# A change to a kernel

A Trainium2 kernel in raw Bass. Each change is traced through the code before it is run; then its result is given, and at the end why.

## The inputs

From the reference program:

~~~python
kernel_name = 'mk_perceiver_d1_seqx_r4_b6d09a'
~~~

The reference program's inputs, by name, type and shape:

~~~text
x: float32 [1, 128, 512]
ctx_2048: float32 [1, 12544, 512]
L0_xattn_Wq: float32 [512, 2048]
L0_xattn_Wk: float32 [512, 2048]
L0_xattn_Wv: float32 [512, 2048]
L0_xattn_Wo: float32 [2048, 512]
L0_attn_log_decay: float32 [16]
L0_attn_Wq: float32 [512, 512]
L0_attn_Wk: float32 [512, 512]
L0_attn_Wv: float32 [512, 512]
L0_attn_Wo: float32 [512, 512]
L0_attn_Wg1: float32 [512, 32]
L0_attn_Wg2: float32 [32, 512]
L0_attn_norm_w: float32 [512]
L0_ffn_w1: float32 [2048, 512]
L0_ffn_b1: float32 [2048]
L0_ffn_ln_g: float32 [2048]
L0_ffn_ln_b: float32 [2048]
L0_ffn_w2: float32 [512, 2048]
L0_ffn_b2: float32 [512]
~~~

## The kernel

This version passes the check below. Parts that the changes do not touch are left out, as marked.

~~~python
from contextlib import ExitStack
import concourse.bass as bass
from concourse import mybir
P = 128
D = 512
KC = D // P
H = 16
HD = 128
SKV = 12544
CT = 2
CW = CT * P
NCH = SKV // CW
CHW = KC * CW + CT * D
PW = CHW // H
QW = 4 * PW
F = 2048
AH = 16
AHD = D // AH
WP = 16
EPS = 1e-5
NP = H // 2
WIN = 3
RING = 4
BLK = 2 * P
SLOT = 2 * 7 * BLK
LAG = 2
CTX_SCALE = 4.0
Q_SCALE = 16.0
P_SCALE = 2.0 ** 14
EXP_SCALE = float(HD) ** -0.5 / (CTX_SCALE * Q_SCALE)
MAGIC = 1.5 * 2.0 ** 23
LOWEST = -3.0e38
ALU = mybir.AluOpType
ACT = mybir.ActivationFunctionType
# ... lines 35 to 37 left out
AX = mybir.AxisListType
def make_steps():
    steps = []
    for r in range(-1, NCH // WIN + 1):
        for e in range(NP):
            a = r * WIN + e * WIN // NP
            lo, hi = max(a, 0), min(a + WIN, NCH)
            if lo < hi:
                steps.append((e, lo, hi - lo))
    return steps
STEPS = make_steps()
NS = len(STEPS)
def user(c, last):
    of = [k for k, (_, a, w) in enumerate(STEPS) if a <= c < a + w]
    return of[-1] if last else of[0]
def make_splits():
    at = [-1 if c == 0 else user(c, False) - 2 if c < RING else user(c - RING, True) + 1 for c in range(NCH)]
    assert all(b - a >= 2 for a, b in zip(at, at[1:])) and all(user(c, False) - at[c] >= 2 for c in range(1, NCH))
    return at
SPLIT_AT = make_splits()
def ring_slot(c):
    return (c + 3) % RING
def window(k):
    _, a, w = STEPS[k]
    slots = sorted(ring_slot(c) for c in range(a, a + w))
    if slots == [0, 1, 3]:
        return slots, ((0, 1, 2), (3, 1, 1))
    if slots == [0, 2, 3]:
        return slots, ((0, 1, 1), (2, 1, 2))
    return slots, ((slots[0], slots[-1] - slots[0] if w == 2 else 1, w),)
def block_in(k, slot):
    _, a, w = STEPS[k]
    return next(c for c in range(a, a + w) if ring_slot(c) == slot)
def perceiver_layer(nc, x_d, ctx_d, qk_d, vo_d, aw_d, wg1_d, wg2_d, w12_d, ld_d, normw_d, b1_d,
                    lng_d, lnb_d, b2_d, ident_d, diff_d, mask_d, out_d):
    es = ExitStack()
    with es:
        def sb(name, cols, dt=F32):
            return es.enter_context(nc.sbuf_tensor(name, [P, cols], dt))
        def pb(name, cols):
            return es.enter_context(nc.psum_tensor(name, [P, cols], F32))
        def sem(name):
            return es.enter_context(nc.semaphore(name))
        tern_d = nc.dram_tensor("tern_d", [2 * WP, P, D], BF16, kind="Internal").ap()
        TRW = 7 * BLK * RING
        QSW = 7 * BLK
# ... lines 84 to 110 left out
        SL = 2 * D
        un, ut, ot = prob[:, 0:2 * D], prob[:, 2 * D:4 * D], prob[:, 4 * D:4 * D + 2 * P]
        VO = TRW + 3 * QSW
        AQ = VO + 4 * SL
# ... lines 115 to 130 left out
        def acc_of(h):
            at = (h + 4) % H * D
            return acc[:, at:at + D]
        def qk_slot(i):
            return (acc[:, 0:2 * D], wst[:, :], acc[:, 6 * D:8 * D])[i % 3]
        def q32(ii):
            return prob[:, 0:8 * BLK] if ii == 1 else acc[:, 2 * D:6 * D]
# ... lines 138 to 141 left out
        GROUP = 4
        def slot(k, n=1):
            return acc[:, k * D:(k + n) * D]
        def h_rows_t(n):
            return prob[:, n * D // 2:(n + 1) * D // 2].bitcast(BF16)
        def t_moving(k, run, lo, blk, c):
            first, stride, n = run
            at = first * SLOT + ((lo * 7 + blk) * 2 + c) * P
            if n == 1:
                return bulk16[:, at:at + P]
            return bulk16[:, at:at + n * stride * SLOT].rearrange("p (n s) -> p n s", s=stride * SLOT)[:, :, 0:P]
        def t_part(c, lo):
            at = ring_slot(c) * SLOT + lo * 7 * BLK
            return bulk16[:, at:at + 7 * BLK]
        def whole_slot(ring, c):
            return ring[:, ring_slot(c) * SLOT:(ring_slot(c) + 1) * SLOT]
        def q_part(e, lo, blk=0, n=1):
            at = 2 * TRW + ((e * 2 + lo) * 7 + blk) * BLK
            return bulk16[:, at:at + n * BLK]
        def n_part(c, lo, blk):
            at = ring_slot(c) * SLOT + (lo * 7 + blk) * BLK
            return nring16[:, at:at + BLK]
# ... lines 164 to 171 left out
        def h_turned(n):
            return (ps_t, ps_s)[n // 2][:, (n % 2) * D:(n % 2) * D + D // 2].bitcast(BF16)
        def cols(k):
            return STEPS[k][2] * P
        def bank_a(k):
            return ps_s[:, D:D + cols(k)]
        def bank_e(k):
            return ps_s[:, D - cols(k):D]
        def bank_b(k):
            return ps_t[:, D - cols(k):D]
        def bank_d(k):
            return ps_t[:, D:D + cols(k)]
        def row_of(g):
            return (ps_w, ps_v)[g][:, D - BLK:D + BLK]
        def heads_of(k):
            return 2 * STEPS[k][0], 2 * STEPS[k][0] + 1
        def visit(k):
            return sum(e == STEPS[k][0] for e, _, _ in STEPS[:k])
        def alphas(k):
            return sum(visit(i) > 0 for i in range(k + 1))
        Q_ORDER = [h for k in range(NP) for h in heads_of(k)]
        ABS_AT, QUANT_AT = 10, 50
# ... lines 194 to 303 left out
        def prep_at(k):
            return next((c for c in range(NCH) if SPLIT_AT[c] == k), None)
        def turned(engine, c):
            engine.wait_ge(in_nt[c % 2], 16 * (c // 2 + 1))
        def p_at(k, g, lo=0, blk=0):
            return (8 * WIN * P if g else 0) + (lo * (4, 3)[g] + blk) * cols(k)
        def pt_at(k):
            return (k % 2) * 2 * 7 * WIN * P
        def pp_part(k, lo, blk, n=1):
            at = p_at(k, blk // GROUP, lo, blk % GROUP)
            return pp[:, at:at + n * cols(k)]
        def prob_part(k, blk, n=1):
            return prob[:, (blk + 1) * cols(k):(blk + 1 + n) * cols(k)]
        def prob_of(k, g):
            return prob_part(k, (V21, V12)[g], 2)
        def scores_of(k, g):
            n = cols(k)
            return (ps_s, ps_t)[g][:, D - n:D + n]
        def nmax_of(k, g, before=0):
            at = (visit(k) - before) % 2 * H + heads_of(k)[g]
            return nmax[:, at:at + 1]
        def q_piece(i):
            at = 0 if i % 2 else 2 * BLK
            return q32(i // 2)[:, at:at + 2 * BLK]
        def q_blocks(ii):
            return q32(ii)[:, BLK:8 * BLK]
        @block.sync
        def _(sp):
            def load_qk(g):
                if g >= 3:
                    sp.wait_ge(qk_mm, g - 2)
                sp.dma_start(qk_slot(g), qk_d[Q_ORDER[g]]).then_inc(in_qk[g % 3], 16)
            def load_ctx(c):
                if c:
                    sp.wait_ge(ctx_lo, 3 * c)
                for n, blk in enumerate((B11, B12, B21, B22)):
                    sp.dma_start(stage[:, blk * BLK:(blk + 1) * BLK].rearrange("p (c n) -> p c n", c=2),
                                 ctx_d[4 * c + n // 2].rearrange("p (c h n) -> p c h n", c=2, h=2)[:, :, n % 2]).then_inc(in_ctx, 16)
            def turn_n(c):
                sp.wait_ge(ctx_lo, 3 * (c + 1))
                if c >= RING:
                    sp.wait_ge(v4_done, user(c - RING, True) + 1)
                sp.dma_start_transpose(whole_slot(nring16, c).rearrange("p (t q) -> p t q", q=P),
                                       whole_slot(bulk16, c)).then_inc(in_nt[c % 2], 16)
            def turn_p(k, g):
                sp.wait_ge(lo_done, 5 * k + (2, 5)[g])
                if k >= LAG:
                    sp.wait_ge(v4_done, k - 1)
                at, n = p_at(k, g), (8, 6)[g] * cols(k)
                to = pt_at(k) + at
                sp.dma_start_transpose(pt[:, to:to + n].rearrange("p (t q) -> p t q", q=P), pp[:, at:at + n]).then_inc(in_pt[g], 16)
# ... lines 355 to 364 left out
            def load_w(n):
                if n >= 2 * WP + 2:
                    sp.wait_ge(w_quant, n - 2 * WP - 1)
                elif n >= 2:
                    sp.wait_ge(w_abs, n - 1)
                sp.dma_start(wst[:, (n % 2) * D:(n % 2 + 1) * D], w12_d[n % (2 * WP)]).then_inc(in_w[n % 2], 16)
            def store_w(n):
                sp.wait_ge(w_quant, n + 1)
                sp.dma_start(tern_d[n], wter[:, (n % 2) * D:(n % 2 + 1) * D]).then_inc(out_w[n % 2], 16)
            def load_vo(f):
                if f >= 4:
                    sp.wait_ge(out_mm, f - 3)
                sp.dma_start(ring_vo[:, (f % 4) * SL:(f % 4 + 1) * SL], vo_d[Q_ORDER[f]]).then_inc(in_vo[f % 4], 16)
# ... lines 378 to 432 left out
            def rsqrt_guess(n, out, var, w):
                pool.wait_ge(lnx, n)
                nc.gpsimd.tensor_tensor(out, var, mhalf[:, 0:w], ALU.pow).then_inc(lna, 1)
            rsqrt_guess(1, st[:, 9:10], st[:, 8:9], 1)
            def piece(t, n):
                return t[:, n * BLK:(n + 1) * BLK]
            sums_t = [0]
            def sum_t(j, at=None):
                pool.wait_ge(in_ctx, 64 * (j + 1))
                if at is not None:
                    pool.wait_ge(s2_done, at + 1)
                for dst, a, b in ((T1, B12, B11), (T2, B22, T1), (T3, B22, B12), (T4, B21, T2)):
                    nc.gpsimd.tensor_tensor(piece(stage, dst), piece(stage, a), piece(stage, b),
                                            ALU.subtract).then_inc(t_sum, 1)
                    sums_t[0] += 1
                    pool.wait_ge(t_sum, sums_t[0])
            totals = [0]
            def sums(k):
                if not visit(k):
                    return
                pool.wait_ge(al_done, alphas(k))
                h = heads_of(k)[0]
                total = lsum[:, h:h + 2]
                for b, op in ((alpha, ALU.mult), (rsum, ALU.add)):
                    nc.gpsimd.tensor_tensor(total, total, b[:, h:h + 2], op).then_inc(l_done, 1)
                    totals[0] += 1
                    pool.wait_ge(l_done, totals[0])
# ... lines 460 to 476 left out
        def _(act):
            act.wait_ge(ytp, 1)
            nc.scalar.activation(xt[:, :], ps_t[:, 0:D], ACT.Copy).then_inc(ytc, 1)
            def q_copy(ii):
                act.wait_ge(q_mm, ii + 1)
                if ii:
                    act.wait_ge(qk_mm, 2 * ii)
                nc.scalar.activation(qt[:, :], ps_c[:, BLK:2 * BLK], ACT.Copy).then_inc(q_cp, 1)
            def q_out(ii):
                act.wait_ge(qk_mm, 2 * ii + 1)
                if ii >= 2:
                    act.wait_ge(q_lo, ii)
                nc.scalar.activation(q_piece(2 * ii), ps_u[:, :], ACT.Copy, scale=Q_SCALE).then_inc(q_even, 1)
            def q_hi_part(ii):
                act.wait_ge(q_sum, 4 * (ii + 1))
                nc.scalar.activation(q_part(STEPS[ii][0], 0, 0, 7), q_blocks(ii), ACT.Copy).then_inc(q_hi, 1)
            def split_hi(k):
                c = prep_at(k)
                if c is None:
                    return
                act.wait_ge(t_sum, 4 * (c + 1))
                if c >= RING:
                    turned(act, c - RING)
                nc.scalar.activation(t_part(c, 0), stage[:, 0:7 * BLK], ACT.Copy, scale=CTX_SCALE).then_inc(ctx_hi, 1)
            def exp_head(k, g):
                h = heads_of(k)[g]
                act.wait_ge(nm_done[g], k + 1)
                if k:
                    act.wait_ge(lo_done, 5 * k)
                    act.wait_ge(p_sum, 4 * k)
                if visit(k) > 1:
                    act.wait_ge(l_done, 2 * alphas(k - NP))
                total = rsum[:, h:h + 1] if visit(k) else lsum[:, h:h + 1]
                nc.scalar.activation(prob_of(k, g), scores_of(k, g), ACT.Exp, bias=nmax_of(k, g), scale=EXP_SCALE,
                                     accum_out=total).then_inc(exp_done[g], 1)
            def hi_part(k, blk, n, sums):
                g = blk // GROUP
                for e in range(2):
                    act.wait_ge(exp_done[e], k + 1)
                act.wait_ge(p_sum, 4 * k + sums)
                if k:
                    act.wait_ge(in_pt[g], 16 * k)
                nc.scalar.activation(pp_part(k, 0, blk, n), prob_part(k, blk, n), ACT.Copy, scale=P_SCALE).then_inc(hi_done, 1)
            def value_a(k):
                act.wait_ge(v1_done, k + 1)
                if k:
                    act.wait_ge(acc_done[0], k)
                nc.scalar.activation(val_b, val_a, ACT.Copy).then_inc(va_copied, 1)
            def value_e_u(k):
                act.wait_ge(v5_done, k + 1)
                act.wait_ge(d_done, min(k + 1 + LAG, NS))
                nc.scalar.activation(part_e[:, 0:BLK], val_e, ACT.Copy).then_inc(ve_copied, 1)
                act.wait_ge(v6_done, k + 1)
                if k:
                    act.wait_ge(ve_done, k)
                nc.scalar.activation(part_v[:, :], val_b, ACT.Copy).then_inc(vu_copied, 1)
            def step(k):
                ii = k + 2
                act.wait_ge(s1_done, k + 1)
                nc.scalar.activation(bank_b(k), bank_a(k), ACT.Copy).then_inc(a_copied, 1)
                act.wait_ge(s5_done, k + 1)
                if k > LAG:
                    act.wait_ge(vd_done, k - LAG)
                nc.scalar.activation(part_e[:, 0:cols(k)], bank_e(k), ACT.Copy).then_inc(e_copied, 1)
                act.wait_ge(s6_done, k + 1)
                nc.scalar.activation(part_u[:, 0:cols(k)], bank_b(k), ACT.Copy).then_inc(u_copied, 1)
                if ii < NP:
                    q_copy(ii)
                if 0 <= k - ABS_AT < 2 * WP:
                    n = k - ABS_AT
                    piece = wst[:, (n % 2) * D:(n % 2 + 1) * D]
                    act.wait_ge(in_w[n % 2], 16 * (n // 2 + 1))
                    nc.scalar.activation(piece, piece, ACT.Abs, accum_out=wabs[:, n:n + 1]).then_inc(w_abs, 1)
                if ii < NP:
                    q_out(ii)
                exp_head(k, 0)
                if k >= LAG:
                    value_a(k - LAG)
                exp_head(k, 1)
                if k >= LAG:
                    value_e_u(k - LAG)
                hi_part(k, V22, 3, 0)
                hi_part(k, S1, 1, 1)
                hi_part(k, S3, 1, 2)
                hi_part(k, S2, 1, 3)
                hi_part(k, S4, 1, 4)
                if visit(k):
                    for g, h in enumerate(heads_of(k)):
                        last = nc.scalar.activation(alpha[:, h:h + 1], nmax_of(k, g, 1), ACT.Exp, bias=nmax_of(k, g), scale=-1.0)
                    last.then_inc(al_done, 1)
                if ii < NP:
                    q_hi_part(ii)
                split_hi(k + 1)
# ... lines 570 to 610 left out
            def h_tanh(n):
                act.wait_ge(h_done, n + 1)
                nc.scalar.activation(slot(8 + n), slot(n), ACT.Tanh, scale=0.5).then_inc(h_exp, 1)
# ... lines 614 to 628 left out
        def _(v):
            chain = [0]
            def link(ins):
                chain[0] += 1
                ins.then_inc(dve, 1)
                v.wait_ge(dve, chain[0])
            guesses = [0]
            def refine(r, var, tmp):
                guesses[0] += 1
                v.wait_ge(lna, guesses[0])
                if var.shape[1] == 1:
                    link(nc.vector.scalar_tensor_tensor(tmp, r, var, r, ALU.mult, ALU.mult))
                else:
                    link(nc.vector.tensor_tensor(tmp, r, r, ALU.mult))
                    link(nc.vector.tensor_tensor(tmp, tmp, var, ALU.mult))
                link(nc.vector.tensor_scalar(tmp, tmp, -0.5, 1.5, ALU.mult, ALU.add))
                link(nc.vector.tensor_tensor(r, r, tmp, ALU.mult))
            def layer_norm(src, dst):
                link(nc.vector.bn_stats(st[:, 0:6], src))
                link(nc.vector.bn_aggr(st[:, 6:8], st[:, 0:6]))
                nc.vector.tensor_scalar(st[:, 8:9], st[:, 7:8], EPS, None, ALU.add).then_inc(lnx, 1)
                refine(st[:, 9:10], st[:, 8:9], st[:, 10:11])
                nc.vector.tensor_scalar(dst, src, st[:, 6:7], st[:, 9:10], ALU.subtract, ALU.mult).then_inc(ydone, 1)
# ... lines 652 to 654 left out
            def q_out(ii):
                v.wait_ge(qk_mm, 2 * ii + 2)
                if ii >= 2:
                    v.wait_ge(q_lo, ii)
                nc.vector.tensor_scalar(q_piece(2 * ii + 1), ps_a[:, :], Q_SCALE, None, ALU.mult).then_inc(q_odd, 1)
            def q_four_sums(ii):
                v.wait_ge(q_even, ii + 1)
                v.wait_ge(q_odd, ii + 1)
                a21, a22, a11, a12, s1, s2, s3, s4 = (q32(ii)[:, n * BLK:(n + 1) * BLK]
                                                      for n in (0, 1 + A22, 1 + A11, 1 + A12, 1 + S1, 1 + S2, 1 + S3, 1 + S4))
                nc.vector.tensor_tensor(s1, a21, a22, ALU.add).then_inc(q_sum, 1)
                nc.vector.tensor_tensor(s3, a11, a21, ALU.subtract).then_inc(q_sum, 1)
                v.wait_ge(q_sum, 4 * ii + 1)
                nc.vector.tensor_tensor(s2, s1, a11, ALU.subtract).then_inc(q_sum, 1)
                v.wait_ge(q_sum, 4 * ii + 3)
                nc.vector.tensor_tensor(s4, a12, s2, ALU.subtract).then_inc(q_sum, 1)
            def q_lo_part(ii):
                v.wait_ge(q_hi, ii + 1)
                nc.vector.tensor_tensor(q_part(STEPS[ii][0], 1, 0, 7), q_blocks(ii), q_part(STEPS[ii][0], 0, 0, 7),
                                        ALU.subtract).then_inc(q_lo, 1)
            PIECES = ((0, 3), (3, 2), (5, 2))
            def split_lo(k, n):
                c = prep_at(k)
                if c is None:
                    return
                at, m = PIECES[n][0] * BLK, PIECES[n][1] * BLK
                v.wait_ge(ctx_hi, c + 1)
                nc.vector.scalar_tensor_tensor(t_part(c, 1)[:, at:at + m], stage[:, at:at + m], CTX_SCALE,
                                               t_part(c, 0)[:, at:at + m], ALU.mult, ALU.subtract).then_inc(ctx_lo, 1)
            maxima = [0]
            def add_and_max(k, g):
                dst, a, b, done = ((bank_e(k), bank_e(k), part_u, e_done), (bank_d(k), bank_b(k), part_e, d_done))[g]
                if g == 0:
                    v.wait_ge(mx_done, maxima[0])
                nc.vector.tensor_tensor_reduce(dst, a, b[:, 0:cols(k)], 1.0, (mx[:, 0:1], LOWEST)[g], ALU.add, ALU.max,
                                               accum_out=mx[:, 2 + g:3 + g]).then_inc(done, 1)
            def max_head(k, g):
                nc.vector.reduce_max(mx[:, g:g + 1], (bank_a, bank_b)[g](k), AX.X).then_inc(mx_done, 1)
                maxima[0] += 1
            def nm_head(k, g):
                v.wait_ge((e_done, d_done)[g], k + 1)
                if g:
                    v.wait_ge(mx_done, maxima[0])
                    link(nc.vector.tensor_tensor(mx[:, 3:4], mx[:, 1:2], mx[:, 3:4], ALU.max))
                whole = mx[:, 2 + g:3 + g]
                if visit(k):
                    nc.vector.scalar_tensor_tensor(nmax_of(k, g), whole, -EXP_SCALE, nmax_of(k, g, 1), ALU.mult,
                                                   ALU.min).then_inc(nm_done[g], 1)
                else:
                    nc.vector.tensor_scalar(nmax_of(k, g), whole, -EXP_SCALE, None, ALU.mult).then_inc(nm_done[g], 1)
# ... lines 705 to 718 left out
            def lo_part(k, blk, n, place):
                v.wait_ge(hi_done, 5 * k + place)
                nc.vector.scalar_tensor_tensor(pp_part(k, 1, blk, n), prob_part(k, blk, n), P_SCALE, pp_part(k, 0, blk, n),
                                               ALU.mult, ALU.subtract).then_inc(lo_done, 1)
            def add_values(k, g):
                if k < 0:
                    return
                h = heads_of(k)[g]
                v.wait_ge((v4_done, ve_done)[g], k + 1)
                if visit(k):
                    nc.vector.scalar_tensor_tensor(acc_of(h), acc_of(h), alpha[:, h:h + 1], row_of(g), ALU.mult,
                                                   ALU.add).then_inc(acc_done[g], 1)
                else:
                    nc.vector.tensor_copy(acc_of(h), row_of(g)).then_inc(acc_done[g], 1)
            def value_sum_d(k):
                v.wait_ge(v7_done, k + 1)
                v.wait_ge(ve_copied, k + 1)
                if k:
                    v.wait_ge(acc_done[0], k)
                nc.vector.tensor_tensor(val_d, val_b, part_e[:, 0:BLK], ALU.subtract).then_inc(vd_done, 1)
            def value_sum_e(k):
                v.wait_ge(v3_done, k + 1)
                v.wait_ge(vu_copied, k + 1)
                nc.vector.tensor_tensor(val_e, part_v[:, :], val_e, ALU.subtract).then_inc(ve_done, 1)
# ... lines 743 to 758 left out
            def step(k):
                if k:
                    split_lo(k, 0)
                v.wait_ge(s2_done, k + 1)
                max_head(k, 0)
                v.wait_ge(s7_done, k + 1)
                v.wait_ge(e_copied, k + 1)
                add_and_max(k, 1)
                v.wait_ge(s3_done, k + 1)
                v.wait_ge(u_copied, k + 1)
                add_and_max(k, 0)
                nm_head(k, 0)
                v.wait_ge(s4_done, k + 1)
                max_head(k, 1)
                nm_head(k, 1)
                if k + 2 < NP:
                    q_out(k + 2)
                    q_four_sums(k + 2)
                if k == ABS_AT + 2 * WP + 1:
                    v.wait_ge(w_abs, 2 * WP)
                    nc.vector.tensor_reduce(wsc[:, 0:2], wabs[:, :].rearrange("p (m n) -> p m n", m=2), AX.X,
                                            ALU.add).then_inc(w_sum, 1)
                if k == QUANT_AT - 1:
                    v.wait_ge(w_all, 1)
                    link(nc.vector.tensor_scalar(wsc[:, 6:8], wsc[:, 2:4], 1.0 / (F * D), 1e-5, ALU.mult, ALU.max))
                    link(nc.vector.reciprocal(wsc[:, 4:6], wsc[:, 6:8]))
                prob_sum(k, 0)
                split_lo(k, 1)
                quant(k, 0)
                for n in range(1, 4):
                    prob_sum(k, n)
                split_lo(k, 2)
                quant(k, 1)
                if k >= LAG:
                    value_sum_d(k - LAG)
                lo_part(k, V22, 3, 1)
                lo_part(k, S1, 1, 2)
                lo_part(k, S3, 1, 3)
                lo_part(k, S2, 1, 4)
                lo_part(k, S4, 1, 5)
                if k + 2 < NP:
                    q_lo_part(k + 2)
                if k == NP - 2:
                    v.wait_ge(q_lo, NP)
                if k >= LAG:
                    value_sum_e(k - LAG)
                add_values(k - LAG, 1)
                add_values(k - LAG, 0)
                quant(k, 2)
            q_out(0)
# ... lines 809 to 818 left out
            def norm_head(f):
                h = Q_ORDER[f]
                if f == 0:
                    v.wait_ge(l_done, 2 * alphas(NS - 1))
                for g in range(2):
                    v.wait_ge(acc_done[g], NS - LAG if f < 2 else NS)
                nc.vector.reciprocal(rl[:, f % 2:f % 2 + 1], lsum[:, h:h + 1]).then_inc(rl_done, 1)
                v.wait_ge(rl_done, f + 1)
                if f >= 2:
                    v.wait_ge(ut_mm, f - 1)
                nc.vector.tensor_scalar(un[:, (f % 2) * D:(f % 2 + 1) * D], acc_of(h), rl[:, f % 2:f % 2 + 1],
                                        1.0 / (P_SCALE * CTX_SCALE), ALU.mult, ALU.mult).then_inc(un_done, 1)
            def o_copy(f):
                v.wait_ge(o_mm, f + 1)
                if f >= 2:
                    v.wait_ge(out_mm, f - 1)
                nc.vector.tensor_copy(ot[:, (f % 2) * P:(f % 2 + 1) * P], ps_t[:, (f % 2) * D:(f % 2) * D + P]).then_inc(o_cp, 1)
# ... lines 836 to 841 left out
            add_values(NS - 2, 0)
            value_sum_d(NS - 1)
            value_sum_e(NS - 1)
            add_values(NS - 1, 1)
            add_values(NS - 1, 0)
            norm_head(2)
            o_copy(1)
            v.wait_ge(in_const, 16 * 5)
            dec3 = decay[:, :].rearrange("p (j e t) -> p j e t", j=4, e=4)
            ld3 = ld[:, :].rearrange("p (e j o) -> p j e o", e=4, o=1)
            diff3 = diff[:, :].rearrange("p (o t) -> p o t", o=1).to_broadcast([P, 4, P])
            mask3 = mask[:, :].rearrange("p (o t) -> p o t", o=1).to_broadcast([P, 4, P])
            for f in range(2, H):
                if f + 1 < H:
                    norm_head(f + 1)
                o_copy(f)
                if f < 6:
                    nc.vector.tensor_tensor(dec3[:, f - 2], diff3, ld3[:, f - 2].to_broadcast([P, 4, P]), ALU.mult).then_inc(dec_p, 1)
                elif 8 <= f < 12:
                    v.wait_ge(dec_e, 1)
                    nc.vector.tensor_tensor(dec3[:, f - 8], dec3[:, f - 8], mask3, ALU.mult).then_inc(dec_m, 1)
            v.wait_ge(out_mm, H)
            v.wait_ge(in_xr, 16)
            link(nc.vector.tensor_tensor(x1[:, :], ps_u[:, :], xin[:, :], ALU.add))
            layer_norm(x1[:, :], slot(0))
            v.wait_ge(dec_m, 4)
            for j in range(4):
                v.wait_ge(sc_mm, j + 1)
                src = (ps_s[:, 0:D], ps_s[:, D:2 * D], ps_t[:, 0:D], ps_t[:, D:2 * D])[j]
                nc.vector.tensor_tensor(slot(8 + j), src, decay[:, j * D:(j + 1) * D], ALU.mult).then_inc(sc_dec, 1)
            v.wait_ge(a_exp, 1)
            v.wait_ge(ao_mm, 1)
            link(nc.vector.scalar_tensor_tensor(slot(13), slot(12), 1.0, ps_u[:, :], ALU.add, ALU.mult))
            link(nc.vector.tensor_tensor(slot(14), slot(13), slot(13), ALU.mult))
            link(nc.vector.tensor_reduce(ms[:, 0:AH], slot(14).rearrange("p (h e) -> p h e", h=AH), AX.X, ALU.add))
            nc.vector.tensor_scalar(ms[:, AH:2 * AH], ms[:, 0:AH], 0.25 / AHD, EPS, ALU.mult, ALU.add).then_inc(lnx, 1)
            v.wait_ge(in_bc, 16 * 5)
            nc.vector.scalar_tensor_tensor(slot(13), slot(13), 0.5, nwb, ALU.mult, ALU.mult)
            refine(ms[:, 2 * AH:3 * AH], ms[:, AH:2 * AH], ms[:, 0:AH])
            nc.vector.tensor_tensor(slot(14).rearrange("p (h e) -> p h e", h=AH),
                                    slot(13).rearrange("p (h e) -> p h e", h=AH),
                                    ms[:, 2 * AH:3 * AH].rearrange("p (h o) -> p h o", o=1).to_broadcast([P, AH, AHD]),
                                    ALU.mult).then_inc(an_done, 1)
            v.wait_ge(x2_done, 1)
            def row_factors(w, both):
                refine(st[:, 13:14], st[:, 12:13], st[:, 10:11])
                if both:
                    link(nc.vector.tensor_tensor(st[:, 14:15], st[:, 9:10], st[:, 13:14], ALU.mult))
                f = st[:, 14:15] if both else st[:, 13:14]
                link(nc.vector.tensor_scalar(st[:, 17:18], st[:, 17:18], f, 1e-5, ALU.mult, ALU.max))
                link(nc.vector.reciprocal(st[:, 18:19], st[:, 17:18]))
                link(nc.vector.tensor_scalar(st[:, 18:19], st[:, 18:19], 127.0, f, ALU.mult, ALU.mult))
            def to_8_bits(y, dst, ready):
                link(nc.vector.tensor_scalar(y, y, st[:, 18:19], MAGIC, ALU.mult, ALU.add))
                link(nc.vector.tensor_scalar(y, y, MAGIC + 127.0, MAGIC - 128.0, ALU.min, ALU.max))
                nc.vector.tensor_scalar(dst, y, -MAGIC, None, ALU.add).then_inc(ready, 1)
            def back_factor(w):
                link(nc.vector.tensor_scalar(st[:, 19:20], st[:, 17:18], 1.0 / 127.0, wsc[:, 6 + w:7 + w], ALU.mult,
                                             ALU.mult))
            y = slot(0)
            link(nc.vector.bn_stats(st[:, 0:6], x2[:, :]))
            link(nc.vector.bn_aggr(st[:, 6:8], st[:, 0:6]))
            nc.vector.tensor_scalar(st[:, 8:9], st[:, 7:8], EPS, None, ALU.add).then_inc(lnx, 1)
            link(nc.vector.tensor_scalar(y, x2[:, :], st[:, 6:7], None, ALU.subtract))
            refine(st[:, 9:10], st[:, 8:9], st[:, 10:11])
            link(nc.vector.scalar_tensor_tensor(st[:, 12:13], st[:, 9:10], st[:, 7:8], st[:, 9:10], ALU.mult, ALU.mult))
            nc.vector.tensor_scalar(st[:, 12:13], st[:, 12:13], EPS, None, ALU.add).then_inc(lnx, 1)
            link(nc.vector.tensor_reduce(st[:, 17:18], y, AX.X, ALU.max, apply_absolute_value=True))
            row_factors(0, True)
            to_8_bits(y, slot(2)[:, 0:D // 2].bitcast(BF16), f_q)
            back_factor(0)
            def h_in(n):
                v.wait_ge(h_mm, n + 1)
                src = (ps_s[:, 0:D], ps_s[:, D:2 * D], ps_t[:, 0:D], ps_t[:, D:2 * D])[n]
                nc.vector.scalar_tensor_tensor(slot(n), src, st[:, 19:20], b1b[:, n * D:(n + 1) * D], ALU.mult,
                                               ALU.add).then_inc(h_done, 1)
            def h_silu_of(n):
                v.wait_ge(h_exp, n + 1)
                nc.vector.scalar_tensor_tensor(slot(8 + n), slot(8 + n), 1.0, slot(n), ALU.add,
                                               ALU.mult).then_inc(h_silu, 1)
            def h_stats(n):
                v.wait_ge(h_gelu, n + 1)
                link(nc.vector.bn_stats(st[:, 24 + 6 * n:30 + 6 * n], slot(4 + n)))
            h_in(0)
            h_in(1)
            h_silu_of(0)
            h_in(2)
            h_silu_of(1)
            h_stats(0)
            h_in(3)
            h_silu_of(2)
            h_stats(1)
            h_silu_of(3)
            h_stats(2)
            h_stats(3)
            link(nc.vector.bn_aggr(st[:, 6:8], st[:, 24:48]))
            nc.vector.tensor_scalar(st[:, 8:9], st[:, 7:8], EPS, None, ALU.add).then_inc(lnx, 1)
            for n in range(4):
                last = nc.vector.scalar_tensor_tensor(slot(n), slot(4 + n), st[:, 6:7], lngb[:, n * D:(n + 1) * D],
                                                      ALU.subtract, ALU.mult)
            link(last)
            refine(st[:, 9:10], st[:, 8:9], st[:, 10:11])
            for n in range(4):
                nc.vector.scalar_tensor_tensor(slot(n), slot(n), st[:, 9:10], lnbb[:, n * D:(n + 1) * D], ALU.mult,
                                               ALU.add).then_inc(h_norm, 1)
            v.wait_ge(h_norm, 2)
            nc.vector.tensor_reduce(st[:, 48:49], slot(0, 2), AX.X, ALU.max, apply_absolute_value=True)
            v.wait_ge(h_sq, 4)
            link(nc.vector.tensor_reduce(st[:, 16:17], st[:, 20:24], AX.X, ALU.add))
            nc.vector.tensor_scalar(st[:, 12:13], st[:, 16:17], 1.0 / F, EPS, ALU.mult, ALU.add).then_inc(lnx, 1)
            v.wait_ge(h_norm, 4)
            link(nc.vector.tensor_reduce(st[:, 49:50], slot(2, 2), AX.X, ALU.max, apply_absolute_value=True))
            link(nc.vector.tensor_tensor(st[:, 17:18], st[:, 48:49], st[:, 49:50], ALU.max))
            row_factors(1, False)
            for n in range(4):
                to_8_bits(slot(n), slot(12 + n // 2)[:, (n % 2) * D // 2:(n % 2 + 1) * D // 2].bitcast(BF16), f2_q)
            back_factor(1)
            link(nc.vector.tensor_tensor(slot(14), x2[:, :], b2b, ALU.add))
            v.wait_ge(f2_mm, 1)
            nc.vector.scalar_tensor_tensor(slot(15), ps_c[:, :], st[:, 19:20], slot(14), ALU.mult,
                                           ALU.add).then_inc(res, 1)
        @block.tensor
        def _(pe):
            mm = nc.tensor.matmul
            def transposes(dst, src, n, idn):
                for k in range(n):
                    last = nc.tensor.transpose(dst[:, k * P:(k + 1) * P], src[:, k * P:(k + 1) * P], idn[:, :])
                return last
            pe.wait_ge(ydone, 1)
            transposes(ps_t, y0, KC, ident).then_inc(ytp, 1)
            pe.wait_ge(ytc, 1)
            for bank in (ps_t[:, 0:D], ps_b):
                mm(bank, ident[:, :], xt[:, :], start=True, stop=True, skip_group_check=True)
            def q_heads(ii):
                if ii >= 5:
                    pe.wait_ge(acc_done[0], ii - 4)
                for i in (2 * ii, 2 * ii + 1):
                    w = qk_slot(i)
                    pe.wait_ge(in_qk[i % 3], 16 * (i // 3 + 1))
                    for c in range(KC):
                        last = mm(ps_c[:, BLK + (i % 2) * HD:BLK + (i % 2 + 1) * HD], w[:, c * HD:(c + 1) * HD], xt[:, c * P:(c + 1) * P],
                                  start=(c == 0), stop=(c == KC - 1), skip_group_check=True)
                last.then_inc(q_mm, 1)
            def q_prime(i):
                w = qk_slot(i)
                pe.wait_ge(q_cp, i // 2 + 1)
                if i in (2, 3):
                    pe.wait_ge((q_even, q_odd)[i % 2], 1)
                if i >= 10:
                    pe.wait_ge(acc_done[1], i // 2 - 4)
                for c in range(KC):
                    last = mm((ps_u, ps_a)[i % 2][:, c * P:(c + 1) * P], w[:, D + c * P:D + (c + 1) * P],
                              qt[:, (i % 2) * HD:(i % 2 + 1) * HD], start=True, stop=True)
                last.then_inc(qk_mm, 1)
            def product(k, dst, a, b, first, last):
                e = STEPS[k][0]
                for c in range(2):
                    for qlo, tlo in ((0, 0), (0, 1), (1, 0)):
                        at = 0
                        for run in window(k)[1]:
                            n = run[2]
                            out = dst[:, at:at + n * P]
                            ins = mm(out if n == 1 else out.rearrange("p (n m) -> p n m", m=P),
                                     q_part(e, qlo, a)[:, c * P:(c + 1) * P], t_moving(k, run, tlo, b, c),
                                     start=(first and c == 0 and qlo == 0 and tlo == 0 and at == 0),
                                     stop=(last and c == 1 and qlo == 1 and at + n * P == cols(k)), skip_group_check=True)
                            at += n * P
                return ins
            def value_product(k, dst, a, b, first, last):
                w = STEPS[k][2]
                g = a // GROUP
                for n, slot in enumerate(window(k)[0]):
                    c = block_in(k, slot)
                    for plo, clo in ((0, 0), (0, 1), (1, 0)):
                        tile = pt_at(k) + p_at(k, g, plo, a % GROUP) + n * P
                        ins = mm(dst, pt[:, tile:tile + P], n_part(c, clo, b), start=(first and n == 0 and plo == 0 and clo == 0),
                                 stop=(last and n == w - 1 and plo == 1), skip_group_check=True)
                return ins
            def values(k):
                _, lowest, w = STEPS[k]
                pe.wait_ge(in_pt[0], 16 * (k + 1))
                for c in range(max(lowest, lowest + w - 2), lowest + w):
                    turned(pe, c)
                if k:
                    pe.wait_ge(acc_done[0], k)
                    pe.wait_ge(acc_done[1], k)
                if k + 4 < NP:
                    pe.wait_ge(q_even, k + 5)
                value_product(k, val_a, V11, B22, True, False).then_inc(v1_done, 1)
                if k + 4 < NP:
                    pe.wait_ge(q_odd, k + 5)
                value_product(k, val_e, S1, T3, True, False).then_inc(v5_done, 1)
                pe.wait_ge(in_pt[1], 16 * (k + 1))
                pe.wait_ge(va_copied, k + 1)
                value_product(k, val_b, S2, T2, False, False).then_inc(v6_done, 1)
                value_product(k, val_a, V12, B21, False, True)
                pe.wait_ge(vu_copied, k + 1)
                value_product(k, val_b, S3, T1, False, False).then_inc(v7_done, 1)
                pe.wait_ge(ve_copied, k + 1)
                value_product(k, val_e, S4, B11, False, True).then_inc(v3_done, 1)
                pe.wait_ge(vd_done, k + 1)
                value_product(k, val_b, V22, T4, False, True).then_inc(v4_done, 1)
            def step(k):
                _, a, w = STEPS[k]
                if k < NP:
                    pe.wait_ge(q_lo, k + 1)
                if k:
                    pe.wait_ge(exp_done[0], k)
                pe.wait_ge(ctx_lo, 3 * (a + w))
                ii = k + 2
                product(k, bank_a(k), A11, B11, True, False).then_inc(s1_done, 1)
                product(k, bank_e(k), S1, T1, True, False).then_inc(s5_done, 1)
                pe.wait_ge(a_copied, k + 1)
                product(k, bank_b(k), S2, T2, False, False).then_inc(s6_done, 1)
                product(k, bank_a(k), A12, B21, False, True).then_inc(s2_done, 1)
                if ii < NP:
                    q_heads(ii)
                pe.wait_ge(u_copied, k + 1)
                product(k, bank_b(k), S3, T3, False, False).then_inc(s7_done, 1)
                pe.wait_ge(e_copied, k + 1)
                product(k, bank_e(k), S4, B22, False, True).then_inc(s3_done, 1)
                if ii < NP:
                    q_prime(2 * ii)
                pe.wait_ge(d_done, k + 1)
                product(k, bank_b(k), A22, T4, False, True).then_inc(s4_done, 1)
                if ii < NP:
                    q_prime(2 * ii + 1)
                if k >= LAG:
                    values(k - LAG)
            for ii in range(2):
                q_heads(ii)
                q_prime(2 * ii)
                q_prime(2 * ii + 1)
            for k in range(NS):
                step(k)
            def turn(f):
                pe.wait_ge(un_done, f + 1)
                pe.wait_ge(exp_done[0], NS)
                if f >= 2:
                    pe.wait_ge(ut_cp, f - 1)
                transposes(ps_s[:, (f % 2) * D:(f % 2 + 1) * D], un[:, (f % 2) * D:(f % 2 + 1) * D], KC, ident).then_inc(ut_mm, 1)
            def finish(f):
                w = ring_vo[:, (f % 4) * SL:(f % 4 + 1) * SL]
                pe.wait_ge(in_vo[f % 4], 16 * (f // 4 + 1))
                pe.wait_ge(exp_done[1], NS)
                pe.wait_ge(ut_cp, f + 1)
                if f >= 2:
                    pe.wait_ge(o_cp, f - 1)
                for c in range(KC):
                    half = (c + 2) % KC
                    last = mm(ps_t[:, (f % 2) * D:(f % 2) * D + HD], w[:, half * HD:(half + 1) * HD],
                              ut[:, (f % 2) * D + c * P:(f % 2) * D + (c + 1) * P], start=(c == 0), stop=(c == KC - 1))
                last.then_inc(o_mm, 1)
            def add_out(f):
                w = ring_vo[:, (f % 4) * SL:(f % 4 + 1) * SL]
                pe.wait_ge(o_cp, f + 1)
                mm(ps_u[:, :], ot[:, (f % 2) * P:(f % 2 + 1) * P], w[:, D:2 * D], start=(f == 0), stop=(f == H - 1),
                   skip_group_check=True).then_inc(out_mm, 1)
            turn(0)
            turn(1)
            finish(0)
            values(NS - 2)
            values(NS - 1)
            for f in range(1, H):
                if f + 1 < H:
                    turn(f + 1)
                finish(f)
                if f == 1:
                    pe.wait_ge(acc_done[1], NS)
                add_out(f - 1)
            add_out(H - 1)
            def keep_warm(n):
                for _ in range(n):
                    mm(ps_s[:, 0:D], identb[:, :], wter[:, 0:D], start=True, stop=True)
            keep_warm(14)
            pe.wait_ge(ydone, 2)
            transposes(ps_t, acc, KC, ident).then_inc(ytp, 1)
            pe.wait_ge(ytc, 2)
            yt = slot(1)
            for c in range(KC):
                last = mm(ps_a[0:AHD, 0:P], wg1[:, c * AHD:(c + 1) * AHD], yt[:, c * P:(c + 1) * P], start=(c == 0),
                          stop=(c == KC - 1))
            last.then_inc(p_mm, 1)
            for n, (w, s) in enumerate(((aw_q, in_aw), (aw_k, in_aw2[0]))):
                pe.wait_ge(s, 16)
                for e in range(KC):
                    for c in range(KC):
                        last = mm(ps_s[:, n * D + e * P:n * D + (e + 1) * P], w[:, c * D + e * P:c * D + (e + 1) * P],
                                  yt[:, c * P:(c + 1) * P], start=(c == 0), stop=(c == KC - 1))
                last.then_inc(p_mm, 1)
            pe.wait_ge(g1_cp, 1)
            mm(ps_b[:, :], g1t[0:AHD, :], wg2[0:AHD, :], start=True, stop=True).then_inc(p_mm, 1)
            pe.wait_ge(in_aw2[1], 16)
            for c in range(KC):
                last = mm(ps_a[:, :], yt[:, c * P:(c + 1) * P], aw_v[:, c * D:(c + 1) * D], start=(c == 0),
                          stop=(c == KC - 1))
            last.then_inc(p_mm, 1)
            pe.wait_ge(a_silu, 2)
            for j in range(4):
                dst = (ps_s, ps_s, ps_t, ps_t)[j]
                for e in range(4):
                    last = mm(dst[:, (j % 2) * D + e * P:(j % 2) * D + (e + 1) * P],
                              slot(5)[AHD * j:AHD * (j + 1), e * P:(e + 1) * P],
                              slot(3)[AHD * j:AHD * (j + 1), e * P:(e + 1) * P], start=True, stop=True)
                last.then_inc(sc_mm, 1)
            pe.wait_ge(a_silu, 3)
            for j in range(4):
                pe.wait_ge(sc_dec, j + 1)
                for e in range(4):
                    h = 4 * e + j
                    last = mm(ps_u[:, h * AHD:(h + 1) * AHD], slot(8 + j)[:, e * P:(e + 1) * P],
                              slot(7)[:, h * AHD:(h + 1) * AHD], start=True, stop=True)
            last.then_inc(ao_mm, 1)
            mm(ps_c[:, :], ident[:, :], x1[:, :], start=True, stop=False)
            keep_warm(16)
            pe.wait_ge(an_done, 1)
            transposes(ps_t, slot(14), KC, ident).then_inc(at_mm, 1)
            pe.wait_ge(at_cp, 1)
            pe.wait_ge(in_aw2[2], 16)
            for c in range(KC):
                last = mm(ps_c[:, :], slot(1)[:, c * P:(c + 1) * P], aw_o[:, c * D:(c + 1) * D], start=False,
                          stop=(c == KC - 1))
            last.then_inc(ap_mm, 1)
            def second(n):
                pe.wait_ge(f2_tc, n + 1)
                for k in range(4):
                    c = 4 * n + k
                    last = mm(ps_c[:, :], h_rows_t(n)[:, k * P:(k + 1) * P], tern[:, WP * D + c * D:WP * D + (c + 1) * D],
                              start=(c == 0), stop=(c == WP - 1), skip_group_check=True)
                return last
            keep_warm(28)
            pe.wait_ge(f_q, 1)
            transposes(ps_a[:, 0:D // 2].bitcast(BF16), slot(2)[:, 0:D // 2].bitcast(BF16), KC, identb).then_inc(f_tp, 1)
            pe.wait_ge(f_tc, 1)
            pe.wait_ge(in_tern, 32)
            rows_t = prob[:, :].bitcast(BF16)
            for n in range(4):
                for c in range(KC):
                    dst = (ps_s, ps_s, ps_t, ps_t)[n]
                    last = mm(dst[:, (n % 2) * D:(n % 2 + 1) * D], rows_t[:, c * P:(c + 1) * P],
                              tern[:, c * F + n * D:c * F + (n + 1) * D], start=(c == 0), stop=(c == KC - 1))
                last.then_inc(h_mm, 1)
            pe.wait_ge(h_norm, 1)
            keep_warm(24)
            for n in range(4):
                pe.wait_ge(f2_q, n + 1)
                src = slot(12 + n // 2)[:, (n % 2) * D // 2:(n % 2 + 1) * D // 2].bitcast(BF16)
                transposes(h_turned(n), src, 4, identb).then_inc(f2_tp, 1)
                if n:
                    second(n - 1)
            last = second(3)
            last.then_inc(f2_mm, 1)
def kernel(x, ctx_2048, L0_xattn_Wq, L0_xattn_Wk, L0_xattn_Wv, L0_xattn_Wo, L0_attn_log_decay, L0_attn_Wq,
           L0_attn_Wk, L0_attn_Wv, L0_attn_Wo, L0_attn_Wg1, L0_attn_Wg2, L0_attn_norm_w, L0_ffn_w1, L0_ffn_b1,
           L0_ffn_ln_g, L0_ffn_ln_b, L0_ffn_w2, L0_ffn_b2):
    import numpy as np
    import concourse.bacc as bacc
    from concourse.bass_utils import run_bass_kernel_spmd
    def rows(w):
        n, m = w.shape[0] // P, w.shape[1]
        return w.reshape(n, P, m).transpose(1, 0, 2).reshape(P, n * m)
    ctx = np.asarray(ctx_2048).reshape(NCH, CT, P, D)
    ctx_t = ctx.reshape(NCH, CW, KC, P).transpose(0, 3, 2, 1).reshape(NCH, P, KC * CW)
    ctx_n = ctx.transpose(0, 2, 1, 3).reshape(NCH, P, CT * D)
    packed = np.concatenate([ctx_t, ctx_n], axis=2).reshape(NCH, P, 4, QW).transpose(0, 2, 1, 3)
    def heads(w):
        return np.asarray(w).reshape(KC, P, H, HD).transpose(2, 1, 0, 3).reshape(H, P, KC * HD)
    wk_t = np.asarray(L0_xattn_Wk).T.reshape(H, HD, D)
    wo = np.asarray(L0_xattn_Wo).reshape(H, HD, D)
    s, t = np.arange(P)[:, None], np.arange(P)[None, :]
    w1 = rows(np.asarray(L0_ffn_w1).T).reshape(P, WP, D).transpose(1, 0, 2)
    w2 = np.asarray(L0_ffn_w2).T.reshape(WP, P, D)
    arrays = {
        "x": np.asarray(x).reshape(P, D),
        "ctx": packed.reshape(NCH * 4, P, QW),
        "qk": np.concatenate([heads(L0_xattn_Wq), wk_t], axis=2),
        "vo": np.concatenate([heads(L0_xattn_Wv), wo], axis=2),
        "aw": np.stack([rows(np.asarray(w)) for w in (L0_attn_Wq, L0_attn_Wk, L0_attn_Wv, L0_attn_Wo)]),
        "wg1": rows(np.asarray(L0_attn_Wg1)),
        "wg2": np.asarray(L0_attn_Wg2),
        "w12": np.concatenate([w1, w2], axis=0),
        "ld": np.asarray(L0_attn_log_decay),
        "normw": np.asarray(L0_attn_norm_w),
        "b1": np.asarray(L0_ffn_b1),
        "lng": np.asarray(L0_ffn_ln_g),
        "lnb": np.asarray(L0_ffn_ln_b),
        "b2": np.asarray(L0_ffn_b2),
        "ident": np.eye(P, dtype=np.float32),
        "diff": np.maximum(t - s, 0).astype(np.float32),
        "mask": (t >= s).astype(np.float32),
    }
    nc = bacc.Bacc("TRN2", target_bir_lowering=False, num_devices=1)
    ins, args = {}, []
    for name, a in arrays.items():
        a = np.ascontiguousarray(a)
        ins[f"in_{name}"] = a
        args.append(nc.dram_tensor(f"in_{name}", a.shape, mybir.dt.from_np(a.dtype), kind="ExternalInput").ap())
    out = nc.dram_tensor("out", [P, D], F32, kind="ExternalOutput").ap()
    perceiver_layer(nc, *args, out)
    r = run_bass_kernel_spmd(nc, [ins], core_ids=[0])
    return r.results[0]["out"].reshape(1, P, D)
~~~

## The check

Each version is built for the chip and then run in the instruction-level simulator with its race detector on. The run must end, and the outputs must be finite and agree with the reference within bounds. A version can fail by a data race, a semaphore race, a deadlock, NaN or inf, wrong values, a read of memory that it has not written, or a refusal by the build. The simulator fills memory that was never written with NaN and refuses most reads of bytes that still belong to an earlier tile.

## Change 1, to the kernel above

~~~diff
--- before.py
+++ after.py
@@ -1039,6 +1039,7 @@
                 value_product(k, val_b, S3, T1, False, False).then_inc(v7_done, 1)
                 pe.wait_ge(ve_copied, k + 1)
                 value_product(k, val_e, S4, B11, False, True).then_inc(v3_done, 1)
+            def last_value(k):
                 pe.wait_ge(vd_done, k + 1)
                 value_product(k, val_b, V22, T4, False, True).then_inc(v4_done, 1)
             def step(k):
@@ -1050,6 +1051,8 @@
                 pe.wait_ge(ctx_lo, 3 * (a + w))
                 ii = k + 2
                 product(k, bank_a(k), A11, B11, True, False).then_inc(s1_done, 1)
+                if k > LAG:
+                    last_value(k - LAG - 1)
                 product(k, bank_e(k), S1, T1, True, False).then_inc(s5_done, 1)
                 pe.wait_ge(a_copied, k + 1)
                 product(k, bank_b(k), S2, T2, False, False).then_inc(s6_done, 1)
@@ -1097,11 +1100,14 @@
                 pe.wait_ge(o_cp, f + 1)
                 mm(ps_u[:, :], ot[:, (f % 2) * P:(f % 2 + 1) * P], w[:, D:2 * D], start=(f == 0), stop=(f == H - 1),
                    skip_group_check=True).then_inc(out_mm, 1)
+            last_value(NS - 3)
             turn(0)
             turn(1)
             finish(0)
             values(NS - 2)
+            last_value(NS - 2)
             values(NS - 1)
+            last_value(NS - 1)
             for f in range(1, H):
                 if f + 1 < H:
                     turn(f + 1)
~~~

### Trace

1. Hunks.
- `values(k)` ends after `v3_done`. The wait on `vd_done` and the product V22·T4 into `val_b` (`v4_done`) become `last_value(k)`.
- `step(k)` calls `last_value(k - LAG - 1)` after `s1_done` when `k > LAG`. This touches `pt`, `nring16` and the `val_b` bank.
- The tail gains `last_value` for NS-3, NS-2 and NS-1.

2. Coverage. `values(j)` runs in step j+2.
- Step 2: `values(0)` only. Step 3: `last_value(0)`, later `values(1)`. Step 10: `last_value(7)`, then `values(8)`. Step NS-1: `last_value(NS-4)`, then `values(NS-3)`.
- Tail: `last_value(NS-3)`, `values(NS-2)`, its last, `values(NS-1)`, its last.
- Every j is done once and in order, so `v4_done` takes value j+1 after group j, from one engine.

3. Does PE wait on itself? `values(j)` waits `acc_done[0] >= j`, from `add_values(j-1, 0)`, which waits `v4_done >= j`, from `last_value(j-1)`. That sits in step j+2 after s1; `values(j)` ends that step.
- `q_heads(ii)` in step k waits `acc_done[0] >= k-2`. At k=3 that is 1, needing `last_value(0)`, issued earlier in step 3. At k=5 it is 3, needing `last_value(2)`, also earlier in step 5. Both waits are reachable.

4. Vector side. `add_values(k-2, 0)` is the last call of Vector step k but for `quant(k, 2)` and now needs PE step k+1 up to s1 and the moved product.
- PE step k+1 first needs `q_lo >= k+2` (Vector step k-1), `exp_done[0] >= k+1`, and `ctx_lo`.
- `exp_head(k,0)` needs `nm_done[0]`, earlier in Vector step k, and `lo_done >= 5*k`, from step k-1.
- For `ctx_lo`, the assertion `user(c, False) - at[c] >= 2` puts the split at Vector step k-1 or before; block 0 is at -1.
- `vd_done >= k-1` comes from `value_sum_d(k-2)`, before the blocked `add_values`. No cycle is formed.

5. SP. `turn_p(k, g)` waits `v4_done >= k-1`, now met in PE step k+1 rather than k. Does anything in step k need it?
- `hi_part(k)` waits `in_pt >= 16*k`, which is `turn_p(k-1)`, needing `last_value(k-3)` in PE step k. `values(k)` reads it in step k+2.
- `turn_n(c)` waits for u+1, u being the last user of c-4: PE step u+3. Block c is split at u+1 or later, first used at u+3 or later, and its values are read at u+5 or later.
- The SP loop order is left out. Could another order bite? The old `v4_done` of u already required `value_e_u(u)`, behind both exps of step u+2 on the Scalar engine. The new additions are `q_lo` and `ctx_lo`, both settled by Vector step u+1. No later SP command becomes a prerequisite.

6. Memory held longer. `pt_at(k)` alternates by k%2; group j is overwritten by `turn_p(j+2)`, which waits `v4_done >= j+1`. `nring16` reuse waits the same semaphore. Both follow the moved reads.

7. PSUM accumulation. The definition of `val_b` is left out; the initial full-bank matmul into `ps_b` fits it. The Trainium skill's PSUM page says a first matmul clears written bits across its bank, so does a start land there between v7 and V22·T4?
- The only matmul newly in between is `product(k, bank_a(k), ...)`, on `ps_s[:, D:]`. `q_heads` (`ps_c`) and `q_prime` (`ps_u`, `ps_a`) come after `last_value`.
- In the tail, `last_value(NS-3)` precedes every turn. The bits survive.

8. Bank collisions and lost ordering. s1 no longer follows `vd_done`. Its bank was read by `max_head(k,0)` and `exp_head(k,0)`; the exp follows the maxima through `nm_done`, and PE waits `exp_done[0]`.
- `a_copied` then overwrites `bank_b`, read by `exp_head(k,1)`; the Scalar engine has waited both `exp_done` counts in `hi_part`, and that exp follows the Vector maxima.
- The `val_d` write by `value_sum_d` precedes `vd_done`, which PE awaits before `q_heads` can touch `ps_c`.
- The moved matmul meets `val_b` readers: `value_sum_d` is closed by `vd_done`, the Scalar copy by `vu_copied`. `row_of(0)` is read after `v4_done`, and `value_a` next writes after `acc_done[0]`.

9. Accumulator overlays. STEPS begins with e=3, so `add_values(3)` writes acc slots 0 and 1, last used by weights 15 in PE step 5. It waits for products issued after `q_prime(15)`; the delay only widens that gap.

10. Transpose semaphores. `in_nt[c % 2]` for c must follow c-2. `v4_done` of u still implies `values(u)`, whose window ends at c-2 and whose `turned` wait covers it.

11. Tail. `norm_head(0)` needs `acc_done` at NS-2, fed by `last_value(NS-3)`, placed before `turn(0)`. The remaining order is unchanged.

12. Weighing. The riskiest access is the delayed read of `pt` and `nring16` against the next transposes, closed by the `v4_done` waits. The riskiest wait is `add_values(k-2, 0)`, closed by step 4. Unseen SP, Pool and Vector lines leave a small doubt. The forecast is a pass.

Verdict before the run: it passes the check (chance of passing: 90 in 100).

### Result

The version passed the check. It also gave the right result on a Trainium2 chip.

## Why change 1 passed

A near version deadlocked:

~~~text
DeadlockException: Deadlock detected!
simulate(): machine quiescent with 13 timeline(s) still parked — deadlock:
  Core 0: DVE waits for PE, PE waits for DVE.
  Core 0: DVE is stuck at I-17340 (TensorScalarPtr, kernel.py:729): v4_done (Sem169) is 133 and must be >= 134. PE I-36561 (Matmult, kernel.py:1017) would add 1, but comes 7 instructions after I-36553, where PE is stuck; 2 more instructions would add to it.
  Core 0: PE is stuck at I-36553 (EventSemaphore, just before kernel.py:968): un_done (Sem189) is 0 and must be >= 1. DVE I-17347 (TensorScalarPtr, kernel.py:829) would add 1, but comes 4 instructions after I-17340, where DVE is stuck; 15 more instructions would add to it.
[cut]
~~~

From that version to this one:

~~~diff
--- before.py
+++ after.py
@@ -1101,6 +1101,6 @@
                 mm(ps_u[:, :], ot[:, (f % 2) * P:(f % 2 + 1) * P], w[:, D:2 * D], start=(f == 0), stop=(f == H - 1),
                    skip_group_check=True).then_inc(out_mm, 1)
+            last_value(NS - 3)
             turn(0)
-            last_value(NS - 3)
             turn(1)
             finish(0)
~~~

The split holds most narrowly at the join between the step loop and the tail. `NS` is 136: eight values of e, 17 windows each. PE step 135 issues `last_value(132)` and then `values(133)`, so `v4_done` leaves the loop at 133. The last call but one in Vector step 135, before `quant(k, 2)`, is `add_values(133, 0)`, which waits for `v4_done` 134. Only after it does Vector reach `norm_head(0)`, which waits for `acc_done` `NS - LAG` = 134 and then increments `un_done`. `turn(0)` waits for `un_done` 1. The line that keeps the chain open is `last_value(NS - 3)` placed before `turn(0)`: its `vd_done` 134 comes from `value_sum_d(133)`, already earlier in Vector step 135.

The near version has that call after `turn(0)`. Its message gives exactly this cycle. DVE I-17340 sees `v4_done` 133 and needs 134. PE is parked at I-36553 with `un_done` 0, and I-36561, the matmul that would add to `v4_done`, lies behind it. I-17347, which would add to `un_done`, lies behind I-17340.

The deciding rule comes from the code and the message: each engine's stream stops at its own wait, so an increment must not stand behind a wait that needs it. Inside the loop, the moved call needs only Vector work that precedes the blocked `add_values`.

The trace in hindsight. Step 11 decided the tail: "`norm_head(0)` needs `acc_done` at NS-2, fed by `last_value(NS-3)`, placed before `turn(0)`". That is the link the near version breaks. Step 4 closed the matching question inside the loop. Step 12 ranked the `pt` and `nring16` reads as riskiest and did not list the tail placement. Step 5 rested partly on the unprinted SP loop order, step 7 on the unprinted definition of `val_b`, and step 8 on the unprinted place of `val_d`. The simulator pass settles these doubts for the checker: no deadlock, race or wrong sum came from them. The correct chip result is evidence for that run only.

To carry over. When a product and its semaphore increment are moved later on one engine, also follow the last loop value into the tail: place its increment before any wait on that engine whose producer sits behind a consumer of that increment.
